# A change to a kernel

A Trainium2 kernel in raw Bass for eight cores. Each change is traced through the code before it is run; then its result is given, and at the end why.

## The inputs

From the reference program:

~~~python
kernel_name = 'mk_xattn_ffn_d2_seqx_r8_9bd6ae'
~~~

The reference program's inputs, by name, type and shape, before any split over the cores:

~~~text
x: float32 [16, 256, 128]
ctx_1024: float32 [16, 1601, 128]
mask_BxSxS2_ik1: int32 [16, 256, 1601]
mask_BxS_ik0: int32 [16, 256]
L0_xattn_Wq: float32 [16, 128, 8]
L0_xattn_bq: float32 [16, 8]
L0_xattn_Wk: float32 [16, 128, 8]
L0_xattn_bk: float32 [16, 8]
L0_xattn_Wv: float32 [16, 128, 8]
L0_xattn_bv: float32 [16, 8]
L0_xattn_Wo: float32 [128, 128]
L0_xattn_bo: float32 [128]
L0_ffn_gate_w: float32 [128, 4]
L0_ffn_gate_b: float32 [4]
L0_ffn_dp_w1: float32 [128, 64]
L0_ffn_dp_b1: float32 [64]
L0_ffn_dp_w2: float32 [64, 1]
L0_ffn_dp_b2: float32 [1]
L0_ffn_ew1: float32 [4, 128, 256]
L0_ffn_eb1: float32 [4, 256]
L0_ffn_ew2: float32 [4, 256, 128]
L0_ffn_eb2: float32 [4, 128]
L1_xattn_Wq: float32 [128, 1024]
L1_xattn_Wkv: float32 [128, 2048]
L1_xattn_Wout: float32 [1024, 128]
L1_xattn_bout: float32 [128]
L1_ffn_Wr: float32 [128, 16]
L1_ffn_Wg: float32 [16, 128, 64]
L1_ffn_Wu: float32 [16, 128, 64]
L1_ffn_Wd: float32 [16, 64, 128]
L1_ffn_Sg: float32 [128, 128]
L1_ffn_Su: float32 [128, 128]
L1_ffn_Sd: float32 [128, 128]
~~~

## The kernel

This version passes the check below. Parts that the changes do not touch are left out, as marked.

~~~python
from contextlib import ExitStack
import numpy as np
import concourse.bass as bass
from concourse import mybir
F32 = mybir.dt.float32
F16 = mybir.dt.float16
BF16 = mybir.dt.bfloat16
I32 = mybir.dt.int32
ALU = mybir.AluOpType
ACT = mybir.ActivationFunctionType
AX = mybir.AxisListType
P = 128
BANK = 512
# ... lines 14 to 19 left out
V_EARLY = 4
# ... lines 21 to 28 left out
class Jobs:
    def __init__(self, order, banks):
        self.banks = banks
        self.place = {job: n for n, (job, _) in enumerate(order)}
        self.who = [who for _, who in order]
        assert len(self.place) == len(order)
    def bank(self, job):
        return self.place[job] % self.banks
    def filled(self, job):
        return self.place[job] + 1
    def emptied(self, job):
        n = self.place[job]
        return self.who[n], self.who[:n + 1].count(self.who[n])
    def free(self, job):
        n = self.place[job] - self.banks
# ... lines 44 to 48 left out
def bring_table(nc, sh, function):
    n = sh.tables_brought
    nc.scalar.activation(sh.unused[:, n:n + 1], sh.ident[:, 0:1], function)
# ... lines 52 to 54 left out
def keep_warm(nc, bank, rows, columns, n):
    for _ in range(n):
        nc.tensor.matmul(bank, rows, columns, start=True, stop=True)
class Layernorm:
    def __init__(self, nc, ctx, sh, tag, split, turned=None, xn=None, x16=None):
        self.nc, self.sh, self.split, self.x16, self.whole = nc, sh, split, x16, x16 is None
# ... lines 61 to 78 left out
        nc, sh = self.nc, self.sh
# ... lines 80 to 90 left out
        nc, sh = self.nc, self.sh
# ... lines 92 to 98 left out
    def tensor(self, pe):
        for t in range(self.sh.TT):
            pe.wait_ge(self.s_xn, t + 1)
            mm = self.nc.tensor.transpose(self.turned[:, t * P:(t + 1) * P], self.xn[:, t, :],
                                          self.sh.ident[:, :])
# ... lines 104 to 108 left out
    def scalar_out(self, act):
        if self.split:
            act.wait_ge(self.s_turned, 1)
            self.nc.scalar.activation(self.x16[0][:, :], self.turned, ACT.Copy).then_inc(self.s_hi, 1)
def cross_attention_0(nc, sh, a, B, SQ):
    ctx_in, mask_in = a["ctx_1024"], a["mask_BxSxS2_ik1"]
    Wq, bq, Wk, bk, Wv, bv, Wo, bo = (a["L0_xattn_" + n] for n in ("Wq", "bq", "Wk", "bk", "Wv", "bv", "Wo", "bo"))
    SK = ctx_in.shape[1]
    H, D, DK = Wq.shape
    G, HG, CP = 4, 4, 4
    KT = tiles(SK)
    NT = len(KT)
    CH = tiles(SK, BANK)
    NC = len(CH)
# ... lines 123 to 126 left out
    assert HG * CP * DK == P and H == G * HG and H * DK == P and QT == 2 and B == 2
    INNER = a["L1_xattn_Wq"].shape[1]
    TB = BANK // P
    SLOTS, SCORES, LAG, PV_LAG, AHEAD = 5, 5, 2, 4, 2
    VALUES_FROM, VALUES_EVERY = NT, 3
# ... lines 132 to 144 stand in the diff
    for c in range(NC):
        place(("ctxT", 1, c), 0, NT - 1 + 2 * c)
        place(("k", 1, c), 0, 2 * NT - 5 + 2 * c)
    place(("wo",), 0, U - 5)
    for g in range(G):
        place(("q", 1, g), 0, 3 * NT - 4 + 3 * g) if g < G - 1 else place(("q", 1, g), 1, 2)
    for c in range(NC):
        place(("mask", 1, c), 0, 3 * NT + 4 * c + 7) if c < 2 else place(("mask", 1, c), 1, 4 * c - 5)
        place(("v", 1, c), 0, 3 * NT + 4 * c + 8) if c < 1 else place(("v", 1, c), 1, 4 * c - 4)
    place(("y", 0), 1, PV_LAG + 2)
    for t in range(NT):
# ... lines 156 to 162 stand in the diff
        return j in lead_in or j[:2] == ("k", 0)
    hi_by = {"act": [j for j in order if j[0] in "qk" and early(j)],
             "dve": [j for j in order if j[0] in "qk" and not early(j)]}
    FILL_PIECES = 4
    pool_fills = [(0, c, i) for c in range(2, NC) for i in range(FILL_PIECES)]
    dve_fills = [(0, 0), (0, 1)] + [(1, c) for c in range(NC)]
    pool_fill_at = {n: x for n, x in enumerate(pool_fills)}
    dve_fill_at = {NT + 17 + 2 * c: (1, c) for c in range(NC)}
# ... lines 171 to 173 left out
    with ExitStack() as ctx:
# ... lines 175 to 178 left out
        def sem(name):
            return ctx.enter_context(nc.semaphore("a0_" + name))
# ... lines 181 to 195 left out
        ctx_rows = sb("ctx_rows", [P, NT, D])
        ctxT = [sb(f"ctxT{b}", [D, SK]) for b in range(B)]
# ... lines 198 to 214 left out
        mask1_i = sb("mask1_i", [P, TT], I32)
        w_e1_in = sb("w_e1_in", list(sh.w_e1[0].shape))
        E0 = sh.b2_rows.shape[1]
        b2_in = sb("b2_in", [1, E0, D])
        b2_low = [sb(f"b2_low{i}", [1, E0, D], BF16) for i in range(2)]
# ... lines 220 to 226 stand in the diff
        bank = [ps(f"bank{i}", [P, BANK]) for i in range(2)]
        ln = Layernorm(nc, ctx, sh, "ln0", split=False, turned=score[SCORES - 1][:, :, :].rearrange("p h q -> p (h q)"),
                       xn=e[0][:, 0:TT * P // SQ, :].rearrange("p h (t d) -> p (h t) d", d=P))
        s_x = sem("x_in")
        s_w_in = [sem(f"weights_in_{i}") for i in range(3)]
# ... lines 232 to 250 left out
        s_wq_rows = sem("wq_rows_written")
        s_b_rows = sem("bias_rows_written")
        s_zero = sem("vn_zeroed")
        s_wide = sem("wo_wide_steps")
        s_id = sem("ident_steps")
# ... lines 256 to 265 stand in the diff
        s_qop = sem("q_op_rows_written")
        s_score = sem("scores_ready")
        s_max = sem("neg_max_ready")
        s_exp = sem("exp_done")
        s_rec = sem("recip_ready")
        s_vn = sem("vn_ready")
# ... lines 272 to 277 left out
        def wait_emptied(eng, job):
            who, count = jobs.emptied(job)
            eng.wait_ge(s_emptied[who], count)
        def wait_filled_in(eng, b, c):
            if (b, c) in dve_fills:
                eng.wait_ge(s_fill["dve"], dve_fills.index((b, c)) + 1)
            else:
                eng.wait_ge(s_fill["pool"], [x[:2] for x in pool_fills].count((b, c)) + [x[:2] for x in pool_fills].index((b, c)))
        def wait_mask(eng, b, c):
            if b == c == 0:
                eng.wait_ge(s_mask0_copied, 1)
# ... lines 289 to 296 stand in the diff
            who = "act" if job in hi_by["act"] else "dve"
            eng.wait_ge(s_hi[who], hi_by[who].index(job) + 1)
        late = []
        def all_partitions(x, n):
            return x.rearrange("(o n) -> o n", o=1).to_broadcast([P, n])
# ... lines 302 to 317 left out
        def _(sp):
            WHOLE = SK // P
            def load_ctx(b):
                sp.dma_start(ctx_rows[:, 0:TB, :], ctx_in[b, 0:BANK, :].rearrange("(t p) d -> p t d", p=P)).then_inc(s_ctx_head, 16)
            def load_ctx_rest(b):
                sp.dma_start(ctx_rows[:, TB:WHOLE, :],
                             ctx_in[b, BANK:WHOLE * P, :].rearrange("(t p) d -> p t d", p=P)).then_inc(s_ctx, 16)
                if SK % P:
                    sp.dma_start(ctx_rows[0:SK % P, WHOLE, :], ctx_in[b, WHOLE * P:SK, :]).then_inc(s_ctx, 16)
            def load_mask(b, part, s):
                m = mask_in[b].rearrange("(t p) s -> p t s", p=P)
                sp.dma_start(mask_i[:, :, part], m[:, :, part]).then_inc(s, 16)
            def place_k(b, g, s0, r, s, copies=range(CP)):
                if b:
                    sp.wait_ge(s_score, 2 * NT * ((b - 1) * G + g + 1))
                for c in copies:
                    sp.dma_start(k_op[g][W * c:W * c + W, s0:s0 + r],
                                 k_parts[c % 2][W * g:W * g + W, s0:s0 + r]).then_inc(s, 16)
            def load_w(i, w):
                sp.dma_start(w_stage[i], w.rearrange("h d k -> h (d k)")).then_inc(s_w_in[i], 16)
            sp.dma_start(sh.resid[:, :, :], a["x"].rearrange("b (q p) d -> p (b q) d", p=P)).then_inc(s_x, 16)
# ... lines 339 to 342 left out
            sp.dma_start(bq_in[:, :], bq.rearrange("(g h) k -> g (h k)", g=G)).then_inc(s_b, 16)
            sp.dma_start(bk_in[:, :], bk.rearrange("(o h) k -> o (h k)", o=1)).then_inc(s_b, 16)
            load_mask(0, slice(0, BANK), s_mask_head)
            load_ctx_rest(0)
            load_mask(0, slice(BANK, 2 * BANK), s_mask_second)
            sp.dma_start(bv_all[:, :], bv.rearrange("(o h) k -> o (h k)", o=1).to_broadcast([P, P])).then_inc(s_bv, 16)
            load_mask(0, slice(2 * BANK, SK), s_mask)
            for n, chunks in enumerate(K0_PLACED):
                last = ("k", 0, chunks[-1])
                s0, r = CH[chunks[0]][0], sum(CH[c][1] for c in chunks)
                wait_hi(sp, last)
                place_k(0, 0, s0, r, s_k0[n], (0, 2))
# ... lines 355 to 361 stand in the diff
            for g in range(1, G):
                place_k(0, g, 0, SK, s_k[g])
            sp.dma_start(wo_in[:, :], Wo).then_inc(s_wo, 16)
            sp.dma_start(bo_all[:, :], all_partitions(bo, P)).then_inc(s_wo, 16)
            for c in range(NC):
                wait_filled_in(sp, 0, c)
            load_mask(1, slice(0, BANK), s_mask_head)
            load_mask(1, slice(BANK, SK), s_mask)
            with nc.allow_non_contiguous_dma(reason="narrow weights, once"):
                for dst, src in late:
                    sp.dma_start(dst, src).then_inc(s_late, 16)
            wait_emptied(sp, ("k", 1, NC - 1))
            for g in range(1, G):
                sp.wait_ge(s_k[g], 16 * CP)
            for g in range(G):
                place_k(1, g, 0, SK, s_k[g])
            sp.wait_ge(s_prep, sh.B2_PREPARED)
            for i in range(2):
                sp.dma_start(sh.b2_rows[i + 1:i + 2, :, :], b2_low[i][:, :, :]).then_inc(s_b2, 16)
            sp.wait_ge(s_b2, 32)
            sp.wait_ge(s_wo, 32)
            sp.wait_ge(s_late, 16 * len(late))
        @block.gpsimd
        def _(pool):
            nc.gpsimd.memset(sh.ident[:, :], 0.0).then_inc(s_id, 1)
            pool.wait_ge(s_id, 1)
            nc.gpsimd.affine_select(out=sh.ident[:, :], in_=sh.ident[:, :], compare_op=ALU.not_equal, fill=1.0,
                                    base=0, pattern=[[-1, P]], channel_multiplier=1).then_inc(s_id, 1)
            pool.wait_ge(s_id, 2)
            nc.gpsimd.tensor_scalar(sh.ident_bf[:, :], sh.ident[:, :], 1.0, 1.0, ALU.mult, ALU.mult).then_inc(s_id, 1)
            def fill_piece(b, c, i):
                s0, r = CH[c]
# ... lines 394 to 406 left out
            def place_q(job):
                _, b, g = job
                wait_emptied(pool, job)
# ... lines 410 to 414 left out
            def scaled_v(n):
                b, u = divmod(n, U)
                g, t = divmod(u, NT)
                r, slot = KT[t][1], n % SLOTS
# ... lines 419 to 459 left out
            def split_ctx(b, c):
                w = slice(CH[c][0], CH[c][0] + CH[c][1])
                return halves([x[:, w] for x in sh.ctx16[b]], ctxT[b][:, w])
            def split_w1(pair, src, k):
                w = slice(k * BANK, (k + 1) * BANK)
# ... lines 465 to 481 left out
            for c in range(NC):
                preparations += split_ctx(0, c)
            preparations += [*b2_parts(), mask_1, ones] + [before(i) for i in range(E0)]
            for c in range(NC):
# ... lines 486 to 488 left out
            for pair, src, scale in ((sh.wk1, wkv1_in[:, 0:INNER], True), (sh.wv1, wkv1_in[:, INNER:], False),
# ... lines 490 to 492 left out
                for k in range(pair is sh.wv1, INNER // BANK):
                    preparations += split_w1(pair, src, k)
            assert len(preparations) <= U
            assert VALUES_FROM > values_ready(NC - 1)
# ... lines 497 to 504 left out
            for n in range(UNITS):
# ... lines 506 to 509 left out
                for job in at[n + 1] if n + 1 < UNITS else []:
                    if job[0] == "q":
                        place_q(job)
                if n == NT:
                    widen_wo()
                if n == U:
                    pool.wait_ge(s_late, 16 * len(late))
                    wait_emptied(pool, ("ctxT", B - 1, NC - 1))
# ... lines 518 to 520 left out
        def _(pe):
            def project(b, groups):
                out = bank[jobs.bank(("y", b))]
# ... lines 524 to 530 left out
            def job(j, groups_done=0):
                if jobs.free(j):
                    who, count = jobs.free(j)
                    pe.wait_ge(s_emptied[who], count)
                bk_ = bank[jobs.bank(j)]
                if j[0] == "ctxT":
                    _, b, c = j
                    pe.wait_ge(*((s_ctx, 16 * CTX_DMAS * (b + 1)) if c else (s_ctx_head, 16 * (b + 1))))
                    for t in range(4 * c, min(4 * c + 4, NT)):
                        r = KT[t][1]
                        mm = nc.tensor.transpose(bk_[:, (t % 4) * P:(t % 4) * P + r], ctx_rows[0:r, t, :],
                                                 sh.ident[0:r, 0:r])
                elif j[0] == "mask":
# ... lines 544 to 546 left out
                    for t in range(4 * c, min(4 * c + 4, NT)):
                        s0, r = KT[t]
# ... lines 549 to 551 left out
                elif j[0] == "q":
# ... lines 553 to 557 left out
                elif j[0] == "kd":
                    _, b, c = j
                    s0, r = CH[c]
                    wait_ctxT(pe, b, c)
                    pe.wait_ge(s_wk_first, 1)
                    mm = nc.tensor.matmul(bk_[:, 0:r], wk_rows[:, :, :].rearrange("d c w -> d (c w)"),
                                          ctxT[b][:, s0:s0 + r], start=True, stop=True)
                elif j[0] == "k":
                    _, b, c = j
                    s0, r = CH[c]
                    wait_ctxT(pe, b, c)
                    pe.wait_ge(s_w[1], 1)
                    mm = nc.tensor.matmul(bk_[:, 0:r], w_in[:, 1, :, :].rearrange("d h k -> d (h k)"),
                                          ctxT[b][:, s0:s0 + r], start=True, stop=True)
                elif j[0] == "v":
# ... lines 573 to 575 left out
                    for t in range(4 * c, min(4 * c + 4, NT)):
                        s0, r = KT[t]
                        mm = nc.tensor.matmul(bk_[0:r, (t % 4) * P:(t % 4 + 1) * P], ctxT[b][:, s0:s0 + r],
                                              w_in[:, 2, :, :].rearrange("p h k -> p (h k)"), start=True, stop=True)
                elif j[0] == "v1":
                    s0, r = KT[j[1]]
                    pe.wait_ge(s_prep, values_ready(j[1] // 4))
                    for i, (x, y) in enumerate(PASSES):
                        mm = nc.tensor.matmul(bk_[0:r, :], sh.ctx16[0][x][:, s0:s0 + r], sh.wv1[y][:, 0:BANK],
                                              start=(i == 0), stop=(i == 2))
                elif j[0] == "wo":
                    pe.wait_ge(s_wide, 1 + G)
                    for g in range(G):
                        mm = nc.tensor.transpose(bk_[:, g * P:(g + 1) * P],
                                                 wo_wide[:, g, :, :].rearrange("p h k -> p (h k)"), sh.ident[:, :])
                elif j[0] == "y":
# ... lines 592 to 594 left out
                mm.then_inc(s_filled, 1)
            def scores(n):
                b, u = divmod(n, U)
                g, t = divmod(u, NT)
                s0, r = KT[t]
                if t == 0:
                    pe.wait_ge(s_qop, HG * (q_jobs.index(("q", b, g)) + 1))
                if b == g == 0 and t in [4 * c for c in K0_DIRECT]:
                    pe.wait_ge(s_kd, t // 4 + 1)
                    wait_emptied(pe, ("kd", 0, t // 4))
                elif b == g == 0 and t in [4 * chunks[0] for chunks in K0_PLACED]:
                    pe.wait_ge(s_k0[[4 * chunks[0] for chunks in K0_PLACED].index(t)], 16 * CP)
                elif t == 0:
# ... lines 608 to 610 left out
                for half in range(2):
# ... lines 612 to 614 left out
                    o = score[w % SCORES][0:r, :, :]
# ... lines 616 to 620 left out
            def pv(n):
                b, u = divmod(n, U)
                g, t = divmod(u, NT)
                r = KT[t][1]
# ... lines 625 to 633 left out
            def turn_w(i):
                pe.wait_ge(s_w_in[i], 16)
                rows = w_stage[i].rearrange("h (d k) -> h k d", k=DK)
                for k in range(DK):
                    mm = nc.tensor.transpose(w_turned[i][:, k * H:(k + 1) * H], rows[:, k, :], sh.ident[0:H, 0:H])
                mm.then_inc(s_w_turned[i], 1)
            def turn_biases():
                pe.wait_ge(s_b_rows, 2)
                nc.tensor.transpose(bias_turned[:, 0:G], bq_rows[:, :, :].rearrange("g c w -> g (c w)"), sh.ident[0:G, 0:G])
                nc.tensor.transpose(bias_turned[:, G:G + 1], bk_rows[:, :, :].rearrange("g c w -> g (c w)"),
                                    sh.ident[0:1, 0:1])
                nc.tensor.transpose(bias_turned[:, G + 1:G + 2], bk_in[:, :], sh.ident[0:1, 0:1]).then_inc(s_b_turned, 1)
            def warm(n):
                keep_warm(nc, attn_acc[:, 1, 0:P], sh.ident_bf[:, :], sh.ident_bf[:, :], n)
            turn_w(1)
            turn_w(0)
            warm(4)
            job(lead_in[0])
# ... lines 652 to 658 stand in the diff
                for q in range(QT):
                    mm = nc.tensor.transpose(mask_turned[:, t * SQ + q * P:t * SQ + (q + 1) * P],
# ... lines 661 to 679 stand in the diff
                for j in at[n]:
                    job(j)
                if n >= PV_LAG:
                    pv(n - PV_LAG)
            for n in range(UNITS - PV_LAG, UNITS):
                pv(n)
                if n == UNITS - PV_LAG:
                    who, count = jobs.free(("y", B - 1))
                    pe.wait_ge(s_emptied[who], count)
                    wait_emptied(pe, ("wo",))
                    project(B - 1, range(G - 1))
            keep_warm(nc, score[0][:, 0, 0:P], sh.ident_bf[:, :], sh.ident_bf[:, :], 10)
            job(("y", B - 1), groups_done=G - 1)
            keep_warm(nc, score[0][:, 0, 0:P], sh.ident_bf[:, :], sh.ident_bf[:, :], 16)
        def bias_of(j):
            return (bq_cols[:, j[2]:j[2] + 1], SQ) if j[0] == "q" else (bk_col, CH[j[2]][1])
        def high_part(j):
            return q_mix[:, :] if j[0] == "q" else k_parts[0][:, CH[j[2]][0]:CH[j[2]][0] + CH[j[2]][1]]
        def target_free(eng, j):
            if j[0] == "q" and q_jobs.index(j):
                eng.wait_ge(s_qop, HG * q_jobs.index(j))
            if j[0] == "k" and j[1]:
                for s in s_k0 + s_k[1:]:
                    eng.wait_ge(s, 16 * CP)
        @block.scalar
        def _(act):
# ... lines 706 to 708 left out
            def repeat_group0(dst, i, scale, s):
                act.wait_ge(s_w_turned[i], 1)
                src = w_turned[i].rearrange("d (k h) -> d h k", k=DK)[:, 0:HG, :]
                nc.scalar.activation(dst.rearrange("d c (h k) -> d c h k", h=HG),
                                     src.unsqueeze(1).to_broadcast([D, CP, HG, DK]), ACT.Copy, scale=scale).then_inc(s, 1)
            def place_w(i):
                act.wait_ge(s_w_turned[i], 1)
                nc.scalar.activation(w_in[:, i, :, :], w_turned[i].rearrange("d (k h) -> d h k", k=DK),
                                     ACT.Copy).then_inc(s_w[i], 1)
            def empty(j):
                if j[0] == "kd":
                    s0, r = CH[j[2]]
                    act.wait_ge(s_filled, jobs.filled(j))
                    act.wait_ge(s_b_cols, 1)
                    nc.scalar.activation(k_op[0][:, s0:s0 + r], bank[jobs.bank(j)][:, 0:r], ACT.Identity,
                                         bias=bk_rep).then_inc(s_kd_hi, 1)
                elif j in hi_by["act"]:
                    act.wait_ge(s_filled, jobs.filled(j))
                    act.wait_ge(s_b_cols, 1)
                    target_free(act, j)
# ... lines 729 to 754 stand in the diff
                if n >= SLOTS:
                    act.wait_ge(s_pv, n - SLOTS + 1)
                for i in range(HG):
                    w = 2 * n + i // 2
                    if i % 2 == 0:
                        act.wait_ge(s_max, w + 1)
                    ex = nc.scalar.activation(e[n % SLOTS][0:r, i, :], score[w % SCORES][0:r, i % 2, :], ACT.Exp,
# ... lines 762 to 766 left out
        @block.vector
        def _(dve):
            dve.wait_ge(s_x, 16)
            for t in range(TT):
                nc.vector.bn_stats(sh.stats[:, t, :], sh.resid[:, t, :]).then_inc(s_stats, 1)
# ... lines 772 to 779 stand in the diff
                    s0, r = CH[j[2]]
                    ins = nc.vector.tensor_copy(ctxT[j[1]][:, s0:s0 + r], bk_[:, 0:r])
                elif j[0] == "mask":
                    _, b, c = j
                    turned = bk_[:, :].bitcast(BF16)
                    lo, hi_ = 4 * c, min(4 * c + 4, NT)
                    r = KT[hi_ - 1][1]
# ... lines 787 to 790 left out
                elif j[0] == "v":
                    _, b, c = j
                    lo, hi_ = 4 * c, min(4 * c + 4, NT)
                    r = KT[hi_ - 1][1]
# ... lines 795 to 799 left out
                elif j[0] == "kd":
                    s0, r = CH[j[2]]
# ... lines 802 to 809 left out
                elif j[0] in "qk":
# ... lines 811 to 819 left out
                    if j[0] == "k":
                        s0, r = CH[j[2]]
# ... lines 822 to 824 left out
                elif j[0] == "v1":
                    r = KT[j[1]][1]
                    ins = nc.vector.tensor_copy(sh.v[0][0:r, j[1], :], bk_[0:r, :])
                elif j[0] == "wo":
                    ins = nc.vector.tensor_copy(wo_T[:, :, :], bk_[:, :].rearrange("p (g d) -> p g d", g=G))
                elif j[0] == "y":
                    ins = nc.vector.tensor_tensor(yb[:, :, :], bk_[:, 0:QT * P].rearrange("p (q d) -> p q d", q=QT),
                                                  bo_all[:, :].unsqueeze(1).to_broadcast([P, QT, P]), ALU.add)
                ins.then_inc(s_emptied[jobs.emptied(j)[0]], 1)
# ... lines 834 to 843 left out
            def fill_chunk(b, c):
                s0, r = CH[c]
                dve.wait_ge(*((s_mask_second, 16) if (b, c) == (0, 1) else
                              (s_mask, 16 * (b + 1)) if c else (s_mask_head, 16 * (b + 1))))
                if b and c == 0:
                    dve.wait_ge(s_filled, jobs.filled(("mask", b - 1, NC - 1)))
                nc.vector.tensor_scalar(fill[:, :, s0:s0 + r], mask_i[:, :, s0:s0 + r], 0.0, MASK_FILL,
                                        ALU.is_equal, ALU.mult).then_inc(s_fill["dve"], 1)
            def maximum(n):
                r = KT[n % U % NT][1]
                for w in (2 * n, 2 * n + 1):
                    dve.wait_ge(s_score, w + 1)
                    nc.vector.tensor_reduce(neg_max[n % SLOTS][0:r, w % 2 * 2:w % 2 * 2 + 2],
                                            score[w % SCORES][0:r, :, :], AX.X, ALU.max,
                                            negate=True).then_inc(s_max, 1)
            def reciprocal(n):
                r, slot = KT[n % U % NT][1], n % SLOTS
# ... lines 861 to 864 left out
            def copy_attn(bg):
                b, g = divmod(bg, G)
                dve.wait_ge(s_pv, (bg + 1) * NT)
                if b:
                    dve.wait_ge(s_filled, jobs.filled(("y", b - 1)))
                nc.vector.tensor_copy(attn[:, g, :], attn_acc[:, g % 2, :]).then_inc(s_att, 1)
            dve.wait_ge(s_id, 2)
            nc.vector.tensor_reduce(head_rows[:, :], sh.ident[:, :].rearrange("p (c h k) -> p h c k", c=CP, h=HG),
                                    AX.XY, ALU.add).then_inc(s_const, 1)
            empty(lead_in[0])
            dve.wait_ge(s_b_turned, 1)
            nc.vector.tensor_copy(bias_cols[:, :], bias_turned).then_inc(s_b_cols, 1)
            ln.vector_out(dve)
            fill_chunk(0, 0)
# ... lines 879 to 885 stand in the diff
                if n >= NT and n % NT == PV_LAG:
                    copy_attn(n // NT - 1)
                if n >= AHEAD:
                    maximum(n)
                if n in dve_fill_at:
                    fill_chunk(*dve_fill_at[n])
                for j in at[n - 1] if n else []:
                    empty(j)
# ... lines 894 to 898 left out
            empty(("y", B - 1))
            dve.wait_ge(s_y, B * (1 + QT))
def moe_ffn_0(nc, sh):
    TT, DH = sh.TT, sh.DH
    D, E, HE = sh.w_e1[0].shape
    HC = HE // P
    N = E * HC
    CH = tiles(sh.ctx16[0][0].shape[1], BANK)
    NC = len(CH)
    assert HC == 2 and TT * P == BANK and TT * (DH + E) <= BANK
    HBANKS, YBANKS, VBANKS = 3, 2, 2
    with ExitStack() as ctx:
        def sb(name, shape, dt=F32):
            return ctx.enter_context(nc.sbuf_tensor("f0_" + name, shape, dt))
        def ps(name):
            return ctx.enter_context(nc.psum_tensor("f0_" + name, [P, BANK], F32))
        def sem(name):
            return ctx.enter_context(nc.semaphore("f0_" + name))
# ... lines 917 to 927 left out
        hid = [sb(f"hid{i}", [P, BANK]) for i in range(N)]
# ... lines 929 to 932 left out
        early = [("k", c) for c in range(NC)] + [("v", t) for t in range(V_EARLY)]
        ebank = [*vbank, *ybank, rbank, *hbank]
        obank = [*vbank, *ybank]
        assert len(early) == len(ebank) and len(obank) == E == NC
# ... lines 937 to 953 left out
        def _(sp):
            pass
        @block.tensor
        def _(pe):
            def project(m):
                if m > NC:
# ... lines 960 to 963 left out
                for i, (x, y) in enumerate(PASSES):
                    if kind == "k":
                        s0, r = CH[n]
                        mm = nc.tensor.matmul(out[:, 0:r], sh.wk1[x][:, 0:P], sh.ctx16[0][y][:, s0:s0 + r],
                                              start=(i == 0), stop=(i == 2))
                    else:
                        mm = nc.tensor.matmul(out[:, :], sh.ctx16[0][x][:, n * P:(n + 1) * P], sh.wv1[y][:, BANK:2 * BANK],
# ... lines 971 to 1004 left out
            for m in range(NC):
                project(m)
            ln.tensor(pe)
            project(NC)
# ... lines 1009 to 1017 left out
            for m in range(NC + 1, len(early)):
                project(m)
        @block.scalar
        def _(act):
            def copy_early(m):
                kind, n = early[m]
                act.wait_ge(s_vfilled, m + 1)
                if kind == "k":
                    s0, r = CH[n]
                    nc.scalar.activation(sh.k[0][0][:, s0:s0 + r], ebank[m][:, 0:r], ACT.Copy,
                                         scale=1.0 / W_SCALE).then_inc(s_khi, 1)
                else:
                    nc.scalar.activation(sh.v[1][:, n, :], ebank[m][:, :], ACT.Copy).then_inc(s_v, 1)
# ... lines 1031 to 1037 left out
            copy_early(NC)
# ... lines 1039 to 1054 left out
            for m in range(NC + 1, len(early)):
                copy_early(m)
        @block.vector
        def _(dve):
            tt, ts, stt = nc.vector.tensor_tensor, nc.vector.tensor_scalar, nc.vector.scalar_tensor_tensor
            def k_low(n):
                s0, r = CH[n]
# ... lines 1062 to 1144 left out
def cross_attention_1(nc, sh, a, B, SQ):
    D, INNER = sh.wq1[0].shape
# ... lines 1147 to 1150 left out
    SK = sh.ctx16[0][0].shape[1]
    KT = tiles(SK)
    NT = len(KT)
    CH = tiles(SK, BANK)
    NC = len(CH)
# ... lines 1156 to 1159 left out
    SLOTS, BANKS, QPAIRS = 4, 4, 4
    TB = BANK // P
    assert 2 * DH == P and B == 2 and QT == 2 and INNER == 2 * BANK and NC == 4 and HP == 8 and K_RING == 4
# ... lines 1163 to 1171 left out
    for n in range(1, PAIRS1):
        b, p = divmod(n, HP)
        extra[max(0, QT * n - 3)].append(("q", b, p))
        for c in range(NC):
            extra[0 if n == 1 else QT * n - 3 + c // 2].append(("k", b, p, c))
    extra[U + 1].append(("y", 0))
    def step(s):
        first, second = ([("t", s - 1, i, c) for c in range(NC)] if 1 <= s <= UNITS else [] for i in range(2))
# ... lines 1180 to 1187 left out
    lead_in = [("v", 0, 1, V_EARLY + n) for n in range(4)] + [("q", 0, 0), ("v", 0, 1, V_EARLY + 4)]
    order = lead_in + [j for todo in steps for j in todo if j[0] in ("t", "v", "k", "q", "pv", "y")]
    def emptier(j):
        if j[0] == "t":
            return "dve" if j[2:] in ((0, 3), (1, 0), (1, 2)) else "act"
        return "act" if j[0] in ("k", "pv") or j in lead_in[:2] else "dve"
    jobs = Jobs([(j, emptier(j)) for j in order], BANKS)
    q_jobs, k_jobs = ([j for j in order if j[0] == kind] for kind in "qk")
    with ExitStack() as ctx:
# ... lines 1197 to 1200 left out
        def sem(name):
            return ctx.enter_context(nc.semaphore("a1_" + name))
        qT = [sb(f"qT{i}", [P, QPAIRS, SQ], F16) for i in range(2)]
        kT, v = sh.k, sh.v
        k_in = [sb(f"k_in{i}", [P, BANK]) for i in range(2)]
# ... lines 1206 to 1214 left out
        gu_pieces = [(i, k, min(TB, PAIRS + 1 - k)) for i in range(2) for k in range(0, PAIRS + 1, TB)]
        w_gu_in = [x[:, 0:2 * BANK].bitcast(F32).rearrange("d (n f) -> d n f", f=P) for x in sh.ctx_space[0]]
        CTX_USED = max(jobs.filled(v_left[-1]), jobs.filled(("k", 0, HP - 1, NC - 1)))
        score = ps("score", [P, NC * BANK])
        bank = [ps(f"bank{i}", [P, BANK]) for i in range(BANKS)]
        x16 = [sh.xnT[:, :].bitcast(F16)[:, i * B * SQ:(i + 1) * B * SQ] for i in range(2)]
        ln = Layernorm(nc, ctx, sh, "ln2", split=True, x16=x16, turned=score[:, 0:BANK],
                       xn=outT[:, 0:TT * P // SQ, :].rearrange("p h q -> p (h q)").rearrange("p (t d) -> p t d", t=TT))
        s_filled = sem("bank_filled")
        s_emptied = {who: sem("bank_emptied_by_" + who) for who in ("act", "dve")}
# ... lines 1225 to 1243 left out
        def taken(i, half):
            return score[:, 2 * BANK * i:2 * BANK * i + (SK - 2 * BANK if half else 2 * BANK)]
        def wait_emptied(eng, job):
            who, count = jobs.emptied(job)
            eng.wait_ge(s_emptied[who], count)
# ... lines 1249 to 1252 left out
        def _(sp):
            with nc.allow_non_contiguous_dma(reason="narrow weights, once"):
                for dst, src in late:
                    sp.dma_start(dst, src).then_inc(s_late, 16)
                sp.wait_ge(s_filled, CTX_USED)
                for m, (i, k, n) in enumerate(gu_pieces):
                    if m >= 2:
                        sp.wait_ge(s_split, m - 1)
                    src = a["L1_ffn_" + ("Sg", "Su")[i]]
                    if k < PAIRS:
                        src = a["L1_ffn_" + ("Wg", "Wu")[i]][2 * k:2 * (k + n)].rearrange("e d f -> d e f")
                        sp.dma_start(w_gu_in[m % 2].rearrange("d n (i f) -> d (n i) f", f=F), src).then_inc(s_gu_in[m % 2], 16)
                    else:
                        sp.dma_start(w_gu_in[m % 2][:, 0, :], src).then_inc(s_gu_in[m % 2], 16)
            sp.wait_ge(s_late, 16 * len(late))
        @block.tensor
        def _(pe):
# ... lines 1270 to 1277 left out
            def job(j):
                if jobs.free(j):
                    who, count = jobs.free(j)
                    pe.wait_ge(s_emptied[who], count)
                bk_ = bank[jobs.bank(j)]
# ... lines 1283 to 1287 left out
                elif j[0] == "k":
                    _, b, p, c = j
                    s0, r = CH[c]
# ... lines 1291 to 1293 left out
                elif j[0] == "v":
                    _, b, half, t = j
                    s0, r = KT[t]
                    w = slice(half * BANK, (half + 1) * BANK)
# ... lines 1298 to 1300 left out
                elif j[0] == "t":
                    _, d, i, c = j
                    pe.wait_ge(s_norm, 2 * d + i + 1)
                    for t in range(4 * c, min(4 * c + 4, NT)):
                        s0, r = KT[t]
                        mm = nc.tensor.transpose(bk_[0:r, (t % 4) * P:(t % 4 + 1) * P],
                                                 e[(2 * d + i) % SLOTS][:, s0:s0 + r], sh.ident[:, :])
                elif j[0] == "pv":
                    _, d = j
                    b, p, q = unit(d)
                    wait_emptied(pe, ("t", d, 1, NC - 2))
                    wait_emptied(pe, ("t", d, 1, NC - 1))
# ... lines 1313 to 1323 left out
                mm.then_inc(s_filled, 1)
# ... lines 1325 to 1369 left out
        def _(act):
            ln.scalar(act)
            ln.scalar_out(act)
            def q_high(j):
                _, b, p = j
                n = b * HP + p
                act.wait_ge(s_filled, jobs.filled(j))
# ... lines 1377 to 1380 left out
            def copy_k(j):
                m, r = k_jobs.index(j), CH[j[3]][1]
                act.wait_ge(s_filled, jobs.filled(j))
                if m >= 2:
                    act.wait_ge(s_k, m - 1)
                nc.scalar.activation(k_in[m % 2][:, 0:r], bank[jobs.bank(j)][:, 0:r], ACT.Copy,
                                     scale=1.0 / W_SCALE).then_inc(s_emptied["act"], 1)
            def copy_turned(j):
                act.wait_ge(s_filled, jobs.filled(j))
                if j[1] >= 2:
                    act.wait_ge(s_filled, jobs.filled(("pv", j[1] - 2)))
                dst, src = turned(j)
                nc.scalar.activation(dst, src, ACT.Copy).then_inc(s_emptied["act"], 1)
# ... lines 1394 to 1399 left out
            def copy_out(d):
                b, p, q = unit(d)
                act.wait_ge(s_filled, jobs.filled(("pv", d)))
                if b:
                    act.wait_ge(s_filled, jobs.filled(("y", b - 1)))
                nc.scalar.activation(outT[:, p, q * P:(q + 1) * P], bank[jobs.bank(("pv", d))][:, 0:P],
                                     ACT.Copy).then_inc(s_emptied["act"], 1)
            for j in lead_in:
                if j[0] == "q":
                    q_high(j)
                elif emptier(j) == "act":
                    act.wait_ge(s_filled, jobs.filled(j))
                    nc.scalar.activation(v[j[2]][:, j[3], :], bank[jobs.bank(j)][:, :],
                                         ACT.Copy).then_inc(s_emptied["act"], 1)
# ... lines 1414 to 1428 left out
        def _(pool):
# ... lines 1430 to 1469 left out
            nc.gpsimd.tensor_scalar(sh.ident16[:, :], sh.ident[:, :], 1.0, 1.0, ALU.mult, ALU.mult).then_inc(s_prep, 1)
# ... lines 1471 to 1482 left out
        def _(dve):
            def empty(j):
                dve.wait_ge(s_filled, jobs.filled(j))
                bk_ = bank[jobs.bank(j)]
                if j[0] == "y":
                    add_to_resid(j[1], bk_)
                elif j[0] == "q":
                    n = j[1] * HP + j[2]
                    dve.wait_ge(s_qhi, n + 1)
                    hi, lo = (x[:, n % QPAIRS, :] for x in qT)
                    nc.vector.scalar_tensor_tensor(out=lo, in0=bk_[:, 0:SQ], scalar=-1.0 / W_SCALE, in1=hi,
                                                   op0=ALU.mult, op1=ALU.subtract).then_inc(s_emptied["dve"], 1)
                elif j[0] == "v":
                    _, b, half, t = j
                    if b:
                        dve.wait_ge(s_filled, jobs.filled(("pv", U // 2 * (half + 1) - 1)))
                    r = KT[t][1]
                    nc.vector.tensor_copy(v[half][0:r, t, :], bk_[0:r, :]).then_inc(s_emptied["dve"], 1)
                else:
                    if j[1] >= 2:
                        dve.wait_ge(s_filled, jobs.filled(("pv", j[1] - 2)))
                    dst, src = turned(j)
                    nc.vector.tensor_copy(dst, src).then_inc(s_emptied["dve"], 1)
            def add_to_resid(b, projected):
                nc.vector.tensor_tensor(yb[:, :, :], projected[:, 0:QT * D].rearrange("p (q d) -> p q d", q=QT),
                                        sh.b_out1[:, :].unsqueeze(1).to_broadcast([P, QT, D]),
                                        ALU.add).then_inc(s_emptied["dve"], 1)
                by_dve = [j for j in order if emptier(j) == "dve"]
                dve.wait_ge(s_emptied["dve"], jobs.emptied(("y", b))[1] if b < B - 1 else len(by_dve) + 1)
# ... lines 1512 to 1516 left out
            def take(d, i, half):
# ... lines 1518 to 1521 left out
                if half == 0 and d >= 2:
                    dve.wait_ge(s_filled, jobs.filled(("t", d - 2, i, NC - 1)))
# ... lines 1524 to 1555 left out
def moe_ffn_1(nc, sh, out):
    TT, E, F = sh.TT, sh.order.shape[1], sh.F
    D = sh.w_gu[0].shape[0]
# ... lines 1559 to 1564 left out
    with ExitStack() as ctx:
# ... lines 1566 to 1569 left out
        def sem(name):
            return ctx.enter_context(nc.semaphore("f1_" + name))
# ... lines 1572 to 1621 left out
        def _(sp):
            tiles_out = out.rearrange("b (q p) d -> p (b q) d", p=P)
            for h in range(2):
                sp.wait_ge(s_total, h + 1)
                sp.dma_start(tiles_out[:, h * HALF:(h + 1) * HALF, :],
                             total[:, h * HALF:(h + 1) * HALF, :]).then_inc(s_stored, 16)
            sp.wait_ge(s_stored, 32)
# ... lines 1629 to 1692 left out
        def _(act):
# ... lines 1694 to 1702 left out
            def high(n):
# ... lines 1704 to 1706 left out
                nc.scalar.activation(hid[n % HIDS][0][:, :], gated[n % WIDE][:, :], ACT.Copy).then_inc(s_hi, 1)
# ... lines 1708 to 1792 left out
def program(nc, a, out):
    B, SQ, D = a["x"].shape
    SK = a["ctx_1024"].shape[1]
# ... lines 1796 to 1803 left out
        sh = Shared()
        sh.TT, sh.DH, sh.F, sh.PAIRS, sh.DIM_HEAD = TT, DH, F, E1 * F // P, 64
        sh.resid = sb("resid", [P, TT, D])
        sh.xnT = sb("xnT", [D, B * SQ])
        sh.stats = sb("stats", [P, TT, 6])
        sh.ident = sb("ident", [P, P])
        sh.unused, sh.tables_brought = sb("unused", [P, 16]), 0
        sh.ident_bf = sb("ident_bf", [P, P], BF16)
        sh.ctx_space = [[sb(f"ctx16_{b}_{i}", [D, SK + SK % 2], F16) for i in range(2)] for b in range(B)]
        sh.ctx16 = [[x[:, 0:SK] for x in pair] for pair in sh.ctx_space]
        sh.wq1, sh.wk1, sh.wv1 = ([sb(f"{x}_{i}", [D, INNER], F16) for i in range(2)] for x in ("wq1", "wk1", "wv1"))
        sh.w_out1 = sb("w_out1", [P, INNER // P, D])
        sh.b_out1 = sb("b_out1", [P, D])
        sh.mask_fill = sb("mask_fill", [P, TT])
        sh.v = [ctx.enter_context(nc.sbuf_tensor("v0", [P, -(-SK // P), INNER // 2], F32, side="right"))]
# ... lines 1819 to 1837 left out
        sh.w_gu = [sb(f"w_gu{i}", [D, 2, sh.PAIRS + 1, P], F16) for i in range(2)]
        sh.w_d = sb("w_d", [P, sh.PAIRS + 1, D])
        sh.w_router1 = sb("w_router1", [D, E1])
        sh.select = sb("select", [P, TT, E1, F], F16)
        sh.order = sb("order", [P, E1])
        sh.ident16 = sb("ident16", [P, P], F16)
# ... lines 1844 to 1862 left out
~~~

## The check

Each version is built for the chip and then run in the instruction-level simulator with its race detector on. The run must end, and the outputs must be finite and agree with the reference within bounds. A version can fail by a data race, a semaphore race, a deadlock, NaN or inf, wrong values, a read of memory that it has not written, or a refusal by the build. The simulator fills memory that was never written with NaN and refuses most reads of bytes that still belong to an earlier tile.

## Change 1, to the kernel above

~~~diff
--- before.py
+++ after.py
@@ -132,13 +132,13 @@
     W = HG * DK
     K0_DIRECT = (0,)
     K0_PLACED = tuple((c,) for c in range(len(K0_DIRECT), NC))
-    lead_in = [("ctxT", 0, 0), ("kd", 0, 0), ("q", 0, 0), ("k", 0, 1)]
+    lead_in = [("ctxT", 0, 0), ("kd", 0, 0), ("q", 0, 0)]
     at = {u: [] for u in range(UNITS)}
     def place(job, b, u):
         at[b * U + u].append(job)
-    for u, job in ((0, ("mask", 0, 1)), (1, ("v", 0, 0)), (2, ("ctxT", 0, 2)), (3, ("k", 0, 2)), (4, ("v", 0, 1)),
-                   (5, ("ctxT", 0, 3)), (6, ("mask", 0, 2)), (7, ("k", 0, 3)), (8, ("k", 0, 0)), (8, ("q", 0, 1)),
-                   (9, ("v", 0, 2)), (10, ("mask", 0, 3)), (11, ("v", 0, 3))):
+    for u, job in ((0, ("k", 0, 1)), (1, ("mask", 0, 1)), (1, ("v", 0, 0)), (3, ("k", 0, 2)), (4, ("v", 0, 1)),
+                   (5, ("mask", 0, 2)), (6, ("k", 0, 0)), (7, ("k", 0, 3)), (7, ("q", 0, 1)), (8, ("v", 0, 2)),
+                   (9, ("mask", 0, 3)), (10, ("v", 0, 3))):
         place(job, 0, u)
     for g in range(2, G):
         place(("q", 0, g), 0, NT * g - 6)
@@ -156,7 +156,7 @@
         place(("v1", t), 1, VALUES_FROM + VALUES_EVERY * t)
     order = lead_in + [j for u in range(UNITS) for j in at[u]] + [("y", B - 1)]
     def emptier(j):
-        return "act" if j[:2] == ("ctxT", 0) and j[2] > 1 else "kd" if j[0] == "kd" else "dve"
+        return "kd" if j[0] == "kd" else "dve"
     jobs = Jobs([(j, emptier(j)) for j in order], 2)
     q_jobs = [j for j in order if j[0] == "q"]
     def early(j):
@@ -220,7 +220,7 @@
         score = [ps(f"score{i}", [P, HG // 2, SQ]) for i in range(SCORES)]
         w_stage = [x[0:H, :, :].rearrange("h a b -> h (a b)") for x in e[2:5]]
         mask_turned = score[SCORES - 1][:, :, :].rearrange("p h q -> p (h q)").bitcast(BF16)
-        ctx1_turned = score[2][:, :, :].rearrange("p h q -> p (h q)")
+        ctx_turned = [None] + [x[:, :, :].rearrange("p h q -> p (h q)") for x in score[0:NC - 1]]
         bias_turned = score[3][:, :, :].rearrange("p h q -> p (h q)")[:, 0:G + 2]
         attn_acc = ps("attn_acc", [P, 2, SQ])
         w_turned = [x[:, :, :].rearrange("p h q -> p (h q)")[:, 0:P] for x in (*score[0:2], attn_acc)]
@@ -256,10 +256,10 @@
         s_fill = {"dve": sem("fill_chunks_by_dve"), "pool": sem("fill_pieces_by_pool")}
         s_mask0 = sem("first_mask_chunk_turned")
         s_mask0_copied = sem("first_mask_chunk_copied")
-        s_ctx1 = sem("second_ctx_chunk_turned")
-        s_ctx1_copied = sem("second_ctx_chunk_copied")
+        s_ctx_turned = sem("first_ctx_rest_turned")
+        s_ctx_copied = sem("first_ctx_rest_copied")
         s_filled = sem("bank_filled")
-        s_emptied = {"dve": sem("bank_emptied_dve"), "act": sem("bank_emptied_act"), "kd": sem("k_direct_lo_ready")}
+        s_emptied = {"dve": sem("bank_emptied_dve"), "kd": sem("k_direct_lo_ready")}
         s_hi = {"act": sem("hi_part_ready_act"), "dve": sem("hi_part_ready_dve")}
         s_k0 = [sem(f"k_placed_group0_{n}") for n in range(len(K0_PLACED))]
         s_k = [sem(f"k_placed_group{g}") for g in range(G)]
@@ -289,8 +289,8 @@
             else:
                 wait_emptied(eng, ("mask", b, c))
         def wait_ctxT(eng, b, c):
-            if (b, c) == (0, 1):
-                eng.wait_ge(s_ctx1_copied, 1)
+            if b == 0 and c:
+                eng.wait_ge(s_ctx_copied, c)
             else:
                 wait_emptied(eng, ("ctxT", b, c))
         def wait_hi(eng, job):
@@ -355,7 +355,7 @@
                 wait_emptied(sp, last)
                 place_k(0, 0, s0, r, s_k0[n], (1, 3))
                 if n == len(K0_PLACED) - 2:
-                    sp.wait_ge(s_filled, jobs.filled(("ctxT", 0, NC - 1)))
+                    sp.wait_ge(s_ctx_turned, NC - 1)
                     load_ctx(1)
                     load_ctx_rest(1)
             wait_emptied(sp, ("k", 0, 0))
@@ -652,7 +652,7 @@
             turn_biases()
             warm(6)
             ln.tensor(pe)
-            for j in lead_in[1:-1]:
+            for j in lead_in[1:]:
                 job(j)
             wait_filled_in(pe, 0, 0)
             for t in range(TB):
@@ -661,19 +661,19 @@
                                              fill[:, q, t * P:(t + 1) * P], sh.ident_bf[:, :])
             mm.then_inc(s_mask0, 1)
             pe.wait_ge(s_ctx, 16 * CTX_DMAS)
-            for t in range(TB, 2 * TB):
-                mm = nc.tensor.transpose(ctx1_turned[:, (t - TB) * P:(t - TB + 1) * P], ctx_rows[:, t, :], sh.ident[:, :])
-            mm.then_inc(s_ctx1, 1)
-            warm(14)
-            job(lead_in[-1])
-            warm(4)
+            for c in range(1, NC):
+                for t in range(TB * c, min(TB * c + TB, NT)):
+                    r = KT[t][1]
+                    mm = nc.tensor.transpose(ctx_turned[c][:, t % TB * P:t % TB * P + r], ctx_rows[0:r, t, :],
+                                             sh.ident[0:r, 0:r])
+                mm.then_inc(s_ctx_turned, 1)
+            turn_w(2)
             for i in range(2):
                 pe.wait_ge(s_w[i], 1)
             pe.wait_ge(s_b_cols, 1)
-            wait_ctxT(pe, 0, 1)
+            wait_ctxT(pe, 0, NC - 1)
             for n in range(AHEAD):
                 scores(n)
-            turn_w(2)
             for n in range(UNITS):
                 if n >= AHEAD:
                     scores(n)
@@ -729,26 +729,21 @@
                     bias, N = bias_of(j)
                     nc.scalar.activation(high_part(j), bank[jobs.bank(j)][:, 0:N], ACT.Identity,
                                          bias=bias).then_inc(s_hi["act"], 1)
-                elif jobs.emptied(j)[0] == "act":
-                    s0, r = CH[j[2]]
-                    act.wait_ge(s_filled, jobs.filled(j))
-                    nc.scalar.activation(ctxT[j[1]][:, s0:s0 + r], bank[jobs.bank(j)][:, 0:r],
-                                         ACT.Copy).then_inc(s_emptied["act"], 1)
             repeat_group0(wk_rows[:, :, :], 1, 1.0, s_wk_first)
             repeat_group0(wq_rows[:, 0, :, :], 0, 0.125, s_wq_first)
             place_w(1)
             place_w(0)
-            for j in lead_in[:-1]:
+            for j in lead_in:
                 empty(j)
             act.wait_ge(s_mask0, 1)
             nc.scalar.activation(fillT[:, 0:TB, :], mask_turned.rearrange("p (t q) -> p t q", q=SQ),
                                  ACT.Copy).then_inc(s_mask0_copied, 1)
-            act.wait_ge(s_ctx1, 1)
-            nc.scalar.activation(ctxT[0][:, BANK:2 * BANK], ctx1_turned, ACT.Copy).then_inc(s_ctx1_copied, 1)
-            empty(lead_in[-1])
+            for c in range(1, NC):
+                s0, r = CH[c]
+                act.wait_ge(s_ctx_turned, c)
+                nc.scalar.activation(ctxT[0][:, s0:s0 + r], ctx_turned[c][:, 0:r], ACT.Copy).then_inc(s_ctx_copied, 1)
+            place_w(2)
             for n in range(UNITS):
-                if n == 1:
-                    place_w(2)
                 for j in at[n - 1] if n else []:
                     empty(j)
                 r = KT[n % U % NT][1]
@@ -772,8 +767,6 @@
             dve.wait_ge(s_stats, TT)
             ln.vector(dve)
             def empty(j):
-                if jobs.emptied(j)[0] == "act":
-                    return
                 bk_ = bank[jobs.bank(j)]
                 dve.wait_ge(s_filled, jobs.filled(j))
                 if j[0] == "ctxT":
@@ -879,7 +872,6 @@
             for j in (("q", 0, 0), ("kd", 0, 0)):
                 empty(j)
             fill_chunk(0, 1)
-            empty(("k", 0, 1))
             for n in range(AHEAD):
                 maximum(n)
             for n in range(UNITS):
~~~

### Trace

1. Hunks in order.
 - `lead_in` loses `("k", 0, 1)`; the unit table loses `("ctxT", 0, 2)` and `("ctxT", 0, 3)`, and the k, q, mask and v units shift. Two-bank ring order.
 - `emptier` loses "act"; `s_emptied` loses its "act" semaphore.
 - `ctx1_turned` (score[2]) becomes `ctx_turned[1..3]` = score[0], score[1], score[2].
 - `s_ctx1`/`s_ctx1_copied` become the counters `s_ctx_turned`/`s_ctx_copied`; `wait_ctxT` uses the latter for b = 0 with c >= 1.
 - SP waits `s_ctx_turned` 3 before reloading `ctx_rows`.
 - PE: lead jobs are `lead_in[1:]`; three chunks are transposed before the `s_w` waits; warm-ups go; `turn_w(2)` moves ahead of the first scores.
 - ScalarE: one copy per chunk, `place_w(2)` before the unit loop, the "act" branch of `empty` goes.
 - VectorE: the early return and `empty(("k", 0, 1))` go.

2. Ring order. `lead_in` places ctxT00 = 0, kd = 1, q00 = 2, then k01 = 3 from `at[0]`. q00 has n = 2 - 2 = 0, so it reuses ctxT00's bank, emptied by VectorE. k01 reuses kd's bank, and the "kd" entry stays in `s_emptied`. PE, ScalarE and VectorE all take jobs from the same `at` lists. No printed line still asks for the "act" key. Some Pool waits are in left-out lines. The ring closes.

3. Does moving k01 starve scores? PE fills it in trip n = 0. ScalarE and VectorE empty it at n = 1, each ahead of that engine's trip-4 work; SP then places it, and `scores(4)` waits `s_k0[0]` at 64. A middle trip: k02 in `at[3]` is emptied at n = 4 for t = 8. The last: k03 in `at[7]` is emptied at n = 8 for t = 12. ScalarE's k01 is still in `hi_by["act"]` because `early` accepts `j[:2] == ("k", 0)`. No cycle appears.

4. SP reload. `sp.wait_ge(s_ctx_turned, NC - 1)` sits at n = 1 of three. The third increment rides on the last transpose of chunk 3, and chunk 0 was transposed earlier on PE. The Trainium skill, "TensorE: Matmul & The Clock Gate", states that MATMULs start and complete in program order, so value 3 means all reads of `ctx_rows` are done. PE reaches it without needing SP's later work. Closed.

5. New PSUM targets. Each score tensor is [128, 2, 256] fp32, 2048 bytes, one bank. A chunk puts at most 4 x 128 columns into it. Who else uses these banks early? `w_turned = [... for x in (*score[0:2], attn_acc)]` takes columns 0:128 of score[0] for i = 0, of score[1] for i = 1, and of attn_acc for i = 2. Thus `ctx_turned[1]` overlays `w_turned[0]` and `ctx_turned[2]` overlays `w_turned[1]`. score[2] has no weight view. `mask_turned` is score[4] and `bias_turned` is score[3], neither of which is touched.

6. Readers of `w_turned[0]` and `w_turned[1]`, all on ScalarE in this order:
 - `repeat_group0(wk_rows, 1, ..., s_wk_first)` reads score[1];
 - `repeat_group0(wq_rows[:, 0], 0, ..., s_wq_first)` reads score[0];
 - `place_w(1)` reads score[1], increments `s_w[1]`;
 - `place_w(0)` reads score[0], increments `s_w[0]`.
 The new PE writer is `nc.tensor.transpose(ctx_turned[c][:, ...], ctx_rows[...])`: c = 1 writes score[0] columns 0 to 511, c = 2 writes score[1]. Question: does PE wait for both `place_w` reads first?

7. PE's path to those writes: `turn_w(1)`, `turn_w(0)`, warm, ctxT00, biases, `ln.tensor`, kd, q00, `wait_filled_in(pe, 0, 0)`, mask transposes, `pe.wait_ge(s_ctx, 16 * CTX_DMAS)`, then the chunk loop.
 - kd waits `s_wk_first`, which covers only the first read of score[1].
 - q00's wait lines are left out. Its weights for group 0 are `wq_rows[:, 0]`, announced by `s_wq_first`, which precedes both `place_w` calls.
 - `wait_filled_in(pe, 0, 0)` needs `s_fill["dve"]` = 1. VectorE reaches it through ctxT00, bias columns and `ln.vector_out`; its `empty` for q00 and kd, which could learn of ScalarE's later work, comes after `fill_chunk(0, 0)`.
 - `s_ctx` is incremented by input DMAs; no printed SP wait on ScalarE precedes them.
 - ScalarE's other early instructions (left-out lines at its start) come before `repeat_group0`, so signals from them say nothing about `place_w`.
 The waits that do cover it, `for i in range(2): pe.wait_ge(s_w[i], 1)`, stand after the chunk loop and `turn_w(2)`. In the earlier version they came before `scores(0)`, the first later writer of score[0], while `ctx1_turned` lived in score[2]. The removed `job(lead_in[-1])` (k01, which waits `s_w[1]`) was itself after the `ctx1_turned` writes, so it was no guard there either.

8. Result: `place_w(0)` reading score[0] and chunk 1's transposes writing it have no edge from read to write; the same holds for `place_w(1)` and chunk 2 in score[1]. It is a write-after-read on the same columns 0:128. If they overlap in time, the Trainium skill, "PSUM — Partial Sum Buffer", makes it a PSUM collision too, since two engines use one bank and quadrant. DMA latency for `ctx_rows` may separate them in time, but gives no ordering.

9. Remaining places. ScalarE's copies wait `s_ctx_turned` = c, and PE's `wait_ctxT(pe, 0, NC - 1)` waits 3 copies before `scores(0)` overwrites score[0]; score[2] is covered too. ScalarE is the only incrementer of `s_ctx_copied`, so value c names copies 1..c. PE does not need a `s_ctx_copied` between chunks, as each chunk has its own bank.

10. `turn_w(2)` writes attn_acc columns 0:128 of half 0 before scores; `place_w(2)` reads it before ScalarE's first exp. `warm` writes half 1, on the same PE queue and before `turn_w(2)`. The first `pv` comes at n = 4, after exps queued behind `place_w(2)`. No deadlock: ScalarE blocks on `s_w_turned[2]`, and PE's `turn_w(2)` needs only SP's weight load.

11. Weighing. Dataflow counts and the ring close; no operand is illegal, since ScalarE reads PSUM and writes SBUF. The one fault is the early reuse of score[0] and score[1] ahead of the `s_w` waits. The q00 job's left-out waits are the only printed gap that could cover it, and the weights it uses do not call for `s_w`. On the printed lines the access pair is unordered, so the forecast is a data race reported by the detector, whether or not values change.

Verdict before the run: it fails with a data race (chance of passing: 12 in 100).

### Result

The version failed with a data race.

~~~text
PsumBankConflict: PSUM bank conflict (core 0): PE WRITE(a0_score0) and the earlier Activation READ(a0_score0) both use PSUM bank 0, partitions 0-31, and nothing orders them: the earlier instruction is Activation instruction #7 and engine PE is only synchronized with Activation instructions through #5.
Prior Instruction I-2254 : ACT Activation wait:S[a0_weights_turned_0]>=1 out=[dt.float32@a0_w_in_set:[[384, 128], [1, 128]]] in=[dt.float32@a0_score0_set:[[512, 128], [1, 16], [16, 8]], 0, 1, 0] func=ActivationFunctionType.Copy  update:S[a0_weights_placed_0]++1
Current Instruction I-728 :  PE Matmult wait:S[a0_ctx_rest_in]>=32 out=[dt.float32@a0_score0_set:[[512, 128], [1, 128]]] in=[dt.float32@ident_set:[[128, 128], [1, 128]], dt.float32@a0_ctx_rows_set+512:[[1664, 128], [1, 128]]] start_tensor_calc=True stop_tensor_calc=True is_transpose=True tile_size=(128, 128) tile_position=(0, 0) 
~~~

## Trying a fix

Steps 6 to 8 found it: Activation #7 is `place_w(0)` reading a0_score0, PE is the transpose writing `ctx_turned[1]`, ordered only through Activation #5. Both `s_w` waits must precede the chunk loop; `s_w[1]` likewise protects score[1] for chunk 2.

~~~diff
--- before.py
+++ after.py
@@ -662,4 +662,6 @@
             mm.then_inc(s_mask0, 1)
             pe.wait_ge(s_ctx, 16 * CTX_DMAS)
+            for i in range(2):
+                pe.wait_ge(s_w[i], 1)
             for c in range(1, NC):
                 for t in range(TB * c, min(TB * c + TB, NT)):
@@ -669,6 +671,4 @@
                 mm.then_inc(s_ctx_turned, 1)
             turn_w(2)
-            for i in range(2):
-                pe.wait_ge(s_w[i], 1)
             pe.wait_ge(s_b_cols, 1)
             wait_ctxT(pe, 0, NC - 1)
~~~

The completion of each `place_w` now precedes the transposes that overwrite its source, in score[0] and in score[1]. ScalarE issues both copies before it empties any lead job and needs of PE only `w_turned`, which PE wrote first, so the earlier waits cannot close a cycle. No count or space total changes. The remaining risk is a second fault in the shifted unit table or in left-out waits; the printed ring order makes that less likely. Chance of passing: 85 in 100.

The patched version passed the check.

The patched version passed, so the PE writes now follow both `place_w` reads and no later fault showed; it was not run on a chip. The patch cures the fault: it moves two existing waits and keeps the rest of the change. It gives up the freedom of the chunk transposes, chunk 3 in score[2] included, and of `turn_w(2)` to start before `place_w` completes. The two waits were not tested apart. The try's "Both `s_w` waits must precede the chunk loop" says more than the fault needs: `s_w[0]` must precede chunk 1, but `place_w(1)` only has to be ordered before chunk 2, the first chunk that writes score[1].

## Why change 1 failed

The rule, from the PSUM page and the message: two engines in one bank and quadrant need a semaphore between them. Before the change the early overlay was score[2], which holds no weights, and the `s_w` waits preceded `scores(0)`, the first later writer of score[0].

A chip would be harmed if the accesses met: that page measured collisions with wrong read data, and a late read would also take context values for weights.

The trace in hindsight. Steps 5 to 8 decided it: the overlay and the place of the `s_w` waits. The message names only the score[0] pair. The score[1] pair of step 8 follows from the printed order: `place_w(1)` stands directly before Activation #7, so it is #6, beyond the #5 that PE had reached, and the chunk loop holds no further wait. The patched version orders both.

Step 11 is false in "the only printed gap that could cover it": `Layernorm.tensor`, which PE runs before the writes, also has lines left out, as does the `ln.vector_out` path to `fill_chunk(0, 0)`. Step 7's reading of q00 rested on left-out waits; the message's "only synchronized with Activation instructions through #5" settles that nothing there covers `place_w(0)`.

To carry over. When a change moves a transpose's PSUM output into another tensor, list every view of that tensor and check that the last earlier access to each view by another engine is ordered, directly or through a chain of waits, before the new writer's first write, not merely before a later use.
